# One-hot ring deepened from three slots to four, with the scratch and row buffers around it moved

A Trainium2 kernel in raw Bass, reviewed for correctness before it was run.

## The reference

~~~python
import numpy as np
import jax
import jax.numpy as jnp
def _softmax(x, axis=-1):
    return jax.nn.softmax(x, axis=axis)
def _gelu(x):
    return jax.nn.gelu(x, approximate=True)
def _silu(x):
    return jax.nn.silu(x)
def _sigmoid(x):
    return jax.nn.sigmoid(x)
def _layernorm(x, axis=-1, eps=1e-05):
    m = jnp.mean(x, axis=axis, keepdims=True)
    v = jnp.var(x, axis=axis, keepdims=True)
    return (x - m) / jnp.sqrt(v + eps)
def _scatter_add(tgt, idx, src, axis=0):
    return tgt.at[idx].add(src)
def _segment_sum(src, seg, n):
    return jax.ops.segment_sum(src, seg, n)
kernel_name = 'mk_gnn_preln_d2_gnn_r8_67fe4c'
def setup_inputs(seed: int=0):
    np.random.seed(seed)
    _w = jnp.asarray
    def _rec_inputs():
        import jax
        import jax.numpy as jnp
        _gk = jax.random.key(seed)
        x = -0.0002928 + 1 * jax.random.normal(jax.random.fold_in(_gk, 1), (1024, 512), jnp.float32)
        _s = jax.random.randint(jax.random.fold_in(_gk, 2), (16384,), 0, 1024, jnp.int32)
        _d = jax.random.randint(jax.random.fold_in(_gk, 3), (16384,), 0, 1024, jnp.int32)
        _loop = jnp.arange(1024, dtype=jnp.int32)
        src = jnp.concatenate([_s, _d, _loop])
        dst = jnp.concatenate([_d, _s, _loop])
        _o = jnp.argsort(dst, stable=True)
        src = src[_o]
        dst = dst[_o]
        return (x, src, dst)
    x, src, dst = _rec_inputs()
    def _L0_gnn_setup():
        import jax, jax.numpy as jnp
        import numpy as np
        NEG = -1000000.0
        key = jax.random.key(seed)
        ks = jax.random.split(key, 8)
        N, D_IN, D_Q, D_K, E = (1024, 512, 512, 512, 32768)
        s = 1.0 / np.sqrt(D_IN)
        return {'x': jax.random.normal(ks[0], (N, D_IN), dtype=jnp.float32), 'edge_index': jax.random.randint(ks[1], (2, E), 0, N, dtype=jnp.int64), 'Wq': jax.random.normal(ks[2], (D_IN, D_Q), dtype=jnp.float32) * s, 'bq': jax.random.normal(ks[3], (D_Q,), dtype=jnp.float32) * 0.01, 'Wk': jax.random.normal(ks[4], (D_IN, D_K), dtype=jnp.float32) * s, 'bk': jax.random.normal(ks[5], (D_K,), dtype=jnp.float32) * 0.01, 'Wv': jax.random.normal(ks[6], (D_IN, D_K), dtype=jnp.float32) * s, 'bv': jax.random.normal(ks[7], (D_K,), dtype=jnp.float32) * 0.01}
    _L0_gnn_all = _L0_gnn_setup()
    _L0_gnn_in = {k: v for k, v in _L0_gnn_all.items() if k in ('Wq', 'bq', 'Wk', 'bk', 'Wv', 'bv')}
    del _L0_gnn_all
    def _L1_gnn_setup():
        import jax, jax.numpy as jnp
        import numpy as np
        N = 6250
        DIM = 512
        E = 18750
        key = jax.random.key(seed)
        k_x, k_src, k_dst, k_w, k_b = jax.random.split(key, 5)
        x = jax.random.normal(k_x, (N, DIM), dtype=jnp.float32)
        src = jax.random.randint(k_src, (E,), 0, N)
        dst = jax.random.randint(k_dst, (E,), 0, N)
        edge_index = jnp.stack([src, dst], axis=0)
        bound = 1.0 / np.sqrt(DIM)
        W = jax.random.uniform(k_w, (DIM, DIM), minval=-bound, maxval=bound, dtype=jnp.float32)
        b = jax.random.uniform(k_b, (DIM,), minval=-bound, maxval=bound, dtype=jnp.float32)
        alpha = jnp.float32(0.5)
        return {'x': x, 'edge_index': edge_index, 'num_nodes': N, 'alpha': alpha, 'W': W, 'b': b}
    _L1_gnn_all = _L1_gnn_setup()
    _L1_gnn_in = {k: v for k, v in _L1_gnn_all.items() if k in ('alpha', 'W', 'b')}
    del _L1_gnn_all
    return {'x': x, 'src': src, 'dst': dst, 'L0_gnn_Wq': _L0_gnn_in['Wq'], 'L0_gnn_bq': _L0_gnn_in['bq'], 'L0_gnn_Wk': _L0_gnn_in['Wk'], 'L0_gnn_bk': _L0_gnn_in['bk'], 'L0_gnn_Wv': _L0_gnn_in['Wv'], 'L0_gnn_bv': _L0_gnn_in['bv'], 'L1_gnn_alpha': _L1_gnn_in['alpha'], 'L1_gnn_W': _L1_gnn_in['W'], 'L1_gnn_b': _L1_gnn_in['b']}
def reference(x, src, dst, L0_gnn_Wq, L0_gnn_bq, L0_gnn_Wk, L0_gnn_bk, L0_gnn_Wv, L0_gnn_bv, L1_gnn_alpha, L1_gnn_W, L1_gnn_b):
    import jax
    import jax.numpy as jnp
    def _L0_gnn_ref(x, edge_index, Wq, bq, Wk, bk, Wv, bv):
        import jax, jax.numpy as jnp
        import numpy as np
        NEG = -1000000.0
        q = x @ Wq + bq
        k = x @ Wk + bk
        v = x @ Wv + bv
        N = x.shape[0]
        adj = jnp.zeros((N, N), dtype=x.dtype).at[edge_index[0], edge_index[1]].set(1.0)
        a = q @ k.T / jnp.sqrt(jnp.asarray(q.shape[-1], dtype=x.dtype))
        a = a * adj + (1.0 - adj) * NEG
        attn = jax.nn.softmax(a, axis=-1)
        return attn @ v
    def _L1_gnn_ref(x, edge_index, num_nodes, alpha, W, b):
        import jax, jax.numpy as jnp
        import numpy as np
        N = 6250
        DIM = 512
        E = 18750
        src = edge_index[0]
        dst = edge_index[1]
        agg = jax.ops.segment_sum(x[src], dst, num_segments=num_nodes)
        deg = jax.ops.segment_sum(jnp.ones_like(dst, dtype=x.dtype), dst, num_segments=num_nodes)
        deg = jnp.maximum(deg, 1.0)
        agg = agg / deg[:, None]
        return x + alpha * (agg @ W.T + b)
    edge_index = jnp.stack([src, dst])
    h = jnp.maximum(_layernorm(x, axis=-1), 0.0)
    x = x + _L0_gnn_ref(h, edge_index, L0_gnn_Wq, L0_gnn_bq, L0_gnn_Wk, L0_gnn_bk, L0_gnn_Wv, L0_gnn_bv)
    h = jnp.maximum(_layernorm(x, axis=-1), 0.0)
    x = x + _L1_gnn_ref(h, edge_index, 1024, L1_gnn_alpha, L1_gnn_W, L1_gnn_b)
    return x
_drawn_inputs = setup_inputs
def setup_inputs(seed=0):
    import zlib
    import numpy as np
    out = dict(_drawn_inputs(seed))
    spreads = {}
    factors = {'L0_gnn_bq': 64.0, 'L0_gnn_bk': 64.0, 'L0_gnn_bv': 6.21, 'L1_gnn_b': 7.539}
    for name, (base, spread) in spreads.items():
        noise = np.random.default_rng([zlib.crc32(name.encode()), seed]).standard_normal(out[name].shape)
        drawn = base * np.exp(spread * noise) if base else spread * noise
        out[name] = jnp.asarray(drawn.astype(out[name].dtype))
    for name, factor in factors.items():
        out[name] = (out[name] * factor).astype(out[name].dtype)
    return out
~~~

## The kernel before

This version passed the check below.

Parts that the change does not touch are left out, as marked.

~~~python
import concourse.bass as bass
from concourse import mybir
from contextlib import ExitStack
from itertools import groupby
import math
F32 = mybir.dt.float32
F32R = mybir.dt.float32r
BF16 = mybir.dt.bfloat16
I32 = mybir.dt.int32
I8 = mybir.dt.int8
ALU = mybir.AluOpType
ACT = mybir.ActivationFunctionType
AX = mybir.AxisListType
P = 128
N, D, E = 1024, 512, 33792
NT = N // P
KD = D // P
ET = E // P
HALF = N // 2
NEG = -1.0e6
EPS = 1e-5
SCALE = 1.0 / float(D) ** 0.5
GRP = 64
NG = N // GRP
TPB = 33
EXACT = 4096
BATCH = 8
NB = ET // BATCH
RING = 3
STEP = 4
SLACK, DRIFT = 2.0, 6.0
def width(t):
    u = (BATCH * (t // BATCH) + BATCH / 2) / ET
    return 2 * math.ceil(SLACK + DRIFT * 2 * math.sqrt(u * (1 - u)) + STEP / 2)
WIN = max(width(t) for t in range(ET))
LAG = [i for i in range(1, TPB) if P * i // TPB - P * (i - 1) // TPB < STEP]
def window(t):
    i = t % TPB
    return min(max(P * (t // TPB) + STEP * i - sum(i >= a for a in LAG) + STEP // 2 - width(t) // 2, 0), N - width(t))
def pieces(t):
    w = window(t)
    return [(g, max(w, GRP * g), min(w + width(t), GRP * g + GRP)) for g in range(w // GRP, (w + width(t) - 1) // GRP + 1)]
assert P * max(sum(window(t) <= d < window(t) + width(t) for t in range(ET)) for d in range(N)) < EXACT
FIRST = {g: min(t for t in range(ET) if any(p[0] == g for p in pieces(t))) for g in range(NG)}
LAST = {g: max(t for t in range(ET) if any(p[0] == g for p in pieces(t))) for g in range(NG)}
PE_ORDER = ("Mk0 Mk1 c3 bb M0 c2 M1 c2 T0 M2 T1 M3 T2 T3 c3 G0 G1 G2 G3 c1 V0 T4 c3 V1 T5 c3 T6 V2 V3 T7 c3 V4 V5 c3 G4 G5 "
           "G6 c3 V6 c2 G7 c2 V7 c3")
ACT_ORDER = ("sum0 sum1 sq0 sum2 sq1 sq2 k0 sum3 rows0 M0 k1 sum4 M1 rows1 sq3 T0 rows2 M2 T1 rows3 k2 M3 T2 T3 wv0 k3 wv1 "
           "sum5 sq4 G0 sq5 rows4 G1 k4 sum6 G2 T4 sq6 rows5 k5 sum7 G3 rows6 k6 T5 sq7 V0 k7 V1 rows7 T6 k8 V2 T7 V3 k9 "
           "k10 V4 V5 G4 G5 G6 k11 V6 k12 G7 k13 k14 V7 k15")
DVE_ORDER = ("o7 bb o2 M0 o1 M1 T0 T1 M2 M3 T2 T3 o1 wv0 usum gsum wv1 o1 G0 o2 G1 o3 T4 G2 o1 G3 V0 o1 T5 o1 "
           "o1 V1 o1 T6 o1 V2 T7 V3 V4 o1 V5 o1 o1 G4 G5 G6 o2 V6 o4 G7 o1 V7")
POOL_ORDER = ("sum0 sum1 sum2 sq0 sq1 sum3 sq2 sum4 sq3 sum5 sq4 sq5 sum6 sq6 sum7 sq7")
WARM = 6
# ... lines 55 to 66 left out
PE_STEPS, ACT_STEPS, DVE_STEPS, POOL_STEPS = (steps(order) for order in (PE_ORDER, ACT_ORDER, DVE_ORDER, POOL_ORDER))
PROJ = [s for s in PE_STEPS if s[0] in ("M", "G", "V")]
NPROJ = len(PROJ)
def gnn_kernel(nc, x_d, src_d, dst_d, wqT_d, wkT_d, wk_d, wq_d, bqrow_d, bkrow_d, u_d, wv_d, wT_d, bq_d, bk_d, bv_d, b_d, alpha_d, out_d):
    with ExitStack() as ctx:
        ctx.enter_context(nc.sbuf_tensor("arena", [P, 53150], F32))
# ... lines 73 to 85 left out
                size *= s
            return place(name, shape, dt, region(size))
        KB = 1024
        r_hT, r_G, r_V, r_A = (region(32 * KB) for _ in range(4))
        r_x, r_W0, r_W2, r_W1, r_R = region(16 * KB), region(16 * KB), region(16 * KB), region(16 * KB), region(8 * KB)
        hT = [place("hT_hi", [P, KD, N], F32R, r_hT), place("hT_lo", [P, KD, N], F32R, r_hT + 16 * KB)]
        agT = [place("agT_hi", [P, KD, N], F32R, r_hT), place("agT_lo", [P, KD, N], F32R, r_hT + 16 * KB)]
        GT = [place("GT_hi", [P, NT, KD, P], F32R, r_G), place("GT_lo", [P, NT, KD, P], F32R, r_G + 16 * KB)]
        h2 = [place("h2_hi", [P, NT, D], F32R, r_G), place("h2_lo", [P, NT, D], F32R, r_G + 16 * KB)]
        wq_raw = place("wq_raw", [P, KD, D], F32, r_G + 24 * KB)
        wk_raw = place("wk_raw", [P, KD, D], F32, r_G + 8 * KB)
        wk_rows = place("wk_rows", [P, KD, D], F32, r_V + 16 * KB)
        wq_rows = place("wq_rows", [P, KD, D], F32, r_V + 24 * KB)
        bq_row, g_scr = (place(n, [P, D], F32, r_G + (16 + 2 * i) * KB) for i, n in enumerate(("bq_row", "g_scr")))
        V = [place("V_hi", [P, NT, D], F32R, r_V), place("V_lo", [P, NT, D], F32R, r_V + 16 * KB)]
        h1 = place("h1", [P, NT, D], F32, r_V)
        o_sb = place("o_sb", [P, NT, D], F32, r_V)
        A = place("A", [P, NT, N], F32R, r_A)
        A_f = A[:, :, :].bitcast(F32)
        A_i = A[:, :, :].bitcast(I32)
        R = place("R", [P, NT, N], I8, r_R)
        u_scr = place("u_scr", [P, D], F32, r_R + 2 * KB)
        bk_row = place("bk_row", [P, D], F32, r_R + 6 * KB)
        xs = place("xs", [P, NT, D], F32, r_x)
        wv = [place("wv_hi", [P, KD, D], F32R, r_W0), place("wv_lo", [P, KD, D], F32R, r_W0 + 8 * KB)]
        wv_raw = place("wv_raw", [P, KD, D], F32, r_W0 + 8 * KB)
        KEY = 1280
        iota_i = place("iota_i", [P, NT * WIN], I32, r_W2)
        win_i = place("win_i", [P, ET], I32, r_W2 + KEY)
        win0 = place("win0", [P, ET], F32, r_W2 + 2 * KEY)
        key_t = [place(f"key_t{i}", [P, ET], F32, r_W2 + (3 + i) * KEY) for i in range(3)]
        wide = place("wide", [P, ET], F32, r_W2 + 9 * KEY)
        win_f = place("win_f", [P, ET // TPB, TPB], F32, r_W2 + 10 * KEY)
        top_f = place("top_f", [P, ET], F32, r_W2 + 11 * KEY)
        stray = place("stray", [P, 2, ET], F32, r_V + 24 * KB)
        key_i = [place(f"key_i{i}", [P, ET], I32, r_W2 + (7 + i) * KEY) for i in range(2)]
        M = [place("M_hi", [P, KD, D], F32R, r_W2), place("M_lo", [P, KD, D], F32R, r_W2 + 8 * KB)]
        pr = [place(f"pr{i}", [P, N], F32, r_W0 + 4 * KB * i) for i in range(2)]
        pT = [[place(f"pT_hi{i}", [P, NT, P], F32R, r_W0 + (8 + 8 * i) * KB),
               place(f"pT_lo{i}", [P, NT, P], F32R, r_W0 + (12 + 8 * i) * KB)] for i in range(2)]
        h2f = [place(f"h2f{i}", [P, D], F32, r_W0 + (24 + 2 * i) * KB) for i in range(2)]
        r_st = [place(f"r_st{i}", [P, HALF], F32R, r_W0 + (24 + 2 * i) * KB) for i in range(2)]
        b_sb = place("b_sb", [P, D], F32, r_W0 + 28 * KB)
        bv_sb = place("bv_sb", [P, D], F32, r_W0 + 30 * KB)
        ohL = place("ohL", [P, RING, BATCH, P], BF16, r_W1)
        ohW = place("ohW", [P, RING, BATCH, NT * WIN], BF16, r_W1 + RING * BATCH * P * 2)
        iotaG = place("iotaG", [P, NT, GRP], F32, r_W1 + 13 * KB)
        iotaG0 = place("iotaG0", [P, NT, GRP], F32, r_R + 4 * KB)
        iotaL = place("iotaL", [P, P], BF16, r_W1 + 15 * KB)
        genL = place("genL", [P, 2, P], BF16, r_W1)
        genW = place("genW", [P, 2, NT * GRP], BF16, r_W1 + 1 * KB)
        gen0 = place("gen0", [P, NT * GRP], BF16, r_W1 + 3 * KB)
        gen_key = place("gen_key", [P, ET], F32, r_W1 + 4 * KB)
        gen_i = place("gen_i", [P, ET], I32, r_W1 + 6 * KB)
        gen_lo = place("gen_lo", [P, ET], F32, r_W1 + 8 * KB)
        gen_R = place("gen_R", [P, N], F32R, r_W1 + 6 * KB)
        wt = [place("wt_hi", [P, KD, D], F32R, r_W1), place("wt_lo", [P, KD, D], F32R, r_W1 + 8 * KB)]
        wt_raw = place("wt_raw", [P, KD, D], F32, r_W1 + 8 * KB)
        r_e = region(4 * ET * 4)
        src_i, dst_i = (place(n, [P, ET], I32, r_e + 4 * ET * i) for i, n in enumerate(("src_i", "dst_i")))
        lo_b, key_b = (place(n, [P, ET, 2], BF16, r_e + 4 * ET * (2 + i)) for i, n in enumerate(("lo_b", "key_b")))
        dsum = place("dsum", [P, N], F32R, r_e)
        u_sb = place("u_sb", [P, D], F32, r_e + 2 * 4 * ET)
        iotaW = small("iotaW", [P, NT * WIN], BF16)
        ident, ones_r = small("ident", [P, P], F32), small("ones_r", [P, P], F32R)
        bqk = small("bqk", [P, 2, KD], F32)
        bqk_s = small("bqk_s", [P, 2, KD], F32)
        bprod, g0 = small("bprod", [P, KD + 2], F32), small("g0", [P, KD], F32)
        u_col = small("u_col", [P, KD], F32)
# ... lines 155 to 166 left out
        bank = [ctx.enter_context(nc.psum_tensor(f"bank{i}", [P, 512], F32)) for i in range(8)]
        def sem(name):
            return ctx.enter_context(nc.semaphore(name))
# ... lines 170 to 213 left out
        def _(sp):
# ... lines 215 to 233 left out
            sp.wait_ge(strays, 2)
            sp.dma_start(wq_rows[:, :, :], wq_d.rearrange("(p k) n -> p k n", k=KD)).then_inc(ld_u, 16)
            sp.dma_start(bk_row[:, :], bkrow_d.partition_broadcast(P)).then_inc(ld_u, 16)
            sp.wait_ge(u_dots, KD)
            sp.dma_start(u_d.rearrange("(p k) -> p k", k=KD), u_col[:, :]).then_inc(u_out, 16)
# ... lines 239 to 252 left out
        def _(pool):
# ... lines 254 to 258 left out
            nc.gpsimd.memset(f(ones_r[:, :]), 1.0).then_inc(consts, 1)
            nc.gpsimd.iota(iota_i[:, 0:NT * WIN], [[1, NT * WIN]], base=0, channel_multiplier=0).then_inc(consts, 1)
            nc.gpsimd.memset(deg_g[:, :], 0.0)
            nc.gpsimd.iota(win_i[:, :], [[P, ET // TPB], [STEP, TPB]], base=STEP // 2 - 1, channel_multiplier=0).then_inc(consts, 1)
# ... lines 263 to 266 left out
            link(nc.gpsimd.iota(iotaG0[:, :, :].bitcast(I32), [[N, NT], [1, GRP]], base=0, channel_multiplier=0))
            nc.gpsimd.tensor_copy(iotaG0[:, :, :], iotaG0[:, :, :].bitcast(I32)).then_inc(consts, 1)
            def minus_mean(t):
                pool.wait_ge(summed, t + 1 )
                nc.gpsimd.tensor_scalar(nmean[:, t:t + 1], xsum[:, t:t + 1], -1.0 / D, None, ALU.mult).then_inc(centred, 1)
            def inverse_deviation(layer, t):
                link(nc.gpsimd.tensor_tensor(rstd[:, layer, t:t + 1], var_e[:, layer, t:t + 1], nhalf[:, :], ALU.pow))
            def norm0(t):
                pool.wait_ge(squared, t + 1 )
                link(nc.gpsimd.tensor_scalar(var_e[:, 0, t:t + 1], xsq[:, t:t + 1], 1.0 / D, EPS, ALU.mult, ALU.add))
                inverse_deviation(0, t)
                nc.gpsimd.tensor_tensor(nmr[:, 0, t:t + 1], nmean[:, t:t + 1], rstd[:, 0, t:t + 1], ALU.mult).then_inc(normed, 1)
            def norm1(layer, t):
                pool.wait_ge(stats, t + 1)
                link(nc.gpsimd.tensor_scalar(var_e[:, layer, t:t + 1], mv[:, t, 1:2], EPS, None, ALU.add))
                inverse_deviation(layer, t)
                nc.gpsimd.tensor_scalar(nmr[:, layer, t:t + 1], mv[:, t, 0:1], rstd[:, layer, t:t + 1], -1.0,
                                        ALU.mult, ALU.mult).then_inc(normed, 1)
            def add_bv(t):
                pool.wait_ge(renormed, t + 1)
# ... lines 287 to 289 left out
            link(nc.gpsimd.tensor_scalar(bqk_s[:, :, :], bqk[:, :, :], SCALE, None, ALU.mult))
            nc.gpsimd.tensor_tensor(bprod[:, 0:KD], bqk_s[:, 0, :], bqk[:, 1, :], ALU.mult).then_inc(vec_ready, 1)
            for step, n in POOL_STEPS:
                if step == "sum":
# ... lines 294 to 296 left out
            def fill(i):
# ... lines 298 to 304 left out
                nc.gpsimd.tensor_scalar(pr[i % 2][:, :], pr[i % 2][:, :], 0.0, negc[:, i:i + 1],
                                        ALU.mult, ALU.add).then_inc(filled, 1)
            pool.wait_ge(bb_kept, 1)
            pool.wait_ge(proj, NPROJ)
# ... lines 309 to 328 left out
        def _(act):
# ... lines 330 to 337 left out
            def norm_relu(layer, t, out):
                act.wait_ge(normed, layer * NT + t + 1)
                nc.scalar.activation(out, xs[:, t, :], ACT.Relu, bias=nmr[:, layer, t:t + 1],
                                     scale=rstd[:, layer, t:t + 1]).then_inc(relu, 1)
            act.wait_ge(consts, 2)
            nc.scalar.activation(iotaL[:, :], iota_i[:, 0:P], ACT.Copy).then_inc(tables, 1)
            nc.scalar.activation(iotaW[:, :], iota_i[:, 0:NT * WIN], ACT.Copy, bias=1.0).then_inc(tables, 1)
            act.wait_ge(src_low, 1)
            nc.scalar.activation(lo_b[:, :, :], bcast(key_i[0][:, :], 2, 2), ACT.Copy).then_inc(tables, 1)
# ... lines 347 to 351 left out
            for step, n in ACT_STEPS:
# ... lines 353 to 371 left out
                elif step == "k":
                    act.wait_ge(oh_used, LAST[n] // BATCH + 1)
                    nc.scalar.activation(A[:, :, n * GRP:(n + 1) * GRP], bank[n % 2][:, :].rearrange("p (h d) -> p h d", h=NT),
                                         ACT.Copy).then_inc(count_kept, 1)
                elif step in ("M", "G", "V"):
# ... lines 377 to 379 left out
                    if step == "M":
                        nc.scalar.activation(M[0][:, n, :], ps[:, :], ACT.Copy, scale=SCALE).then_inc(proj_hi, 1)
                    elif step == "G":
                        half, m = n // KD, n % KD
# ... lines 384 to 390 left out
            def rows_once_more(t):
                if t >= 2:
                    act.wait_ge(dots, t - 1)
                nc.scalar.activation(h2f[t % 2][:, :], xs[:, t, :], ACT.Relu, bias=nmr[:, 0, t:t + 1],
                                     scale=rstd[:, 0, t:t + 1]).then_inc(renormed, 1)
            act.wait_ge(proj, proj_index(("G", NT - 1)) + 1)
            rows_once_more(0)
# ... lines 398 to 432 left out
        def _(dve):
# ... lines 434 to 438 left out
            def edge_keys():
                runs = [list(r) for _, r in groupby(range(ET), width)]
                for r in runs:
                    ins = nc.vector.memset(wide[:, r[0]:r[-1] + 1], float(width(r[0])))
                link(ins)
                dve.wait_ge(consts, 3)
                nc.vector.tensor_scalar(top_f[:, :], wide[:, :], -1.0, float(N - 1), ALU.mult, ALU.add)
                link(nc.vector.scalar_tensor_tensor(out=win_f[:, :, :].rearrange("p a b -> p (a b)"), in0=wide[:, :], scalar=-0.5,
                                                    in1=win_i[:, :], op0=ALU.mult, op1=ALU.add))
                for a in LAG:
                    link(nc.vector.tensor_scalar(win_f[:, :, a:TPB], win_f[:, :, a:TPB], -1.0, None, ALU.add))
                link(nc.vector.scalar_tensor_tensor(out=win0[:, :], in0=win_f[:, :, :].rearrange("p a b -> p (a b)"), scalar=-1.0,
                                                    in1=top_f[:, :], op0=ALU.max, op1=ALU.min))
                dve.wait_ge(ld_edges, 32)
                nc.vector.tensor_scalar(key_i[0][:, :], src_i[:, :], P - 1, None, ALU.bitwise_and).then_inc(src_low, 1)
                nc.vector.tensor_scalar(key_i[1][:, :], src_i[:, :], N - P, None, ALU.bitwise_and)
                link(nc.vector.tensor_tensor(key_t[0][:, :], dst_i[:, :], win0[:, :], ALU.subtract))
                link(nc.vector.scalar_tensor_tensor(out=key_t[1][:, :], in0=key_i[1][:, :], scalar=1.0 / P, in1=wide[:, :],
                                                    op0=ALU.mult, op1=ALU.mult))
                nc.vector.tensor_tensor(key_b[:, :, :], bcast(key_t[1][:, :], 2, 2), bcast(key_t[0][:, :], 2, 2), ALU.add)
                nc.vector.tensor_tensor(key_t[2][:, :], key_t[0][:, :], wide[:, :], ALU.subtract).then_inc(past, 1)
                dve.wait_ge(tables, 3)
                dve.wait_ge(past, 1)
            def one_hots(a, b):
                for q in range(a, b):
                    if q >= RING:
                        dve.wait_ge(oh_used, q - RING + 1)
                    tiles = slice(BATCH * q, BATCH * q + BATCH)
                    nc.vector.tensor_tensor(ohL[:, q % RING, :, :].rearrange("p b (m two) -> p b m two", two=2),
                                            bcast(iotaL[:, :].rearrange("p (m two) -> p m two", two=2), 1, BATCH),
                                            bcast(lo_b[:, tiles, :], 2, P // 2), ALU.is_equal)
                    row = NT * width(BATCH * q)
                    nc.vector.tensor_tensor(
                        ohW[:, q % RING, :, 0:row].rearrange("p b (m two) -> p b m two", two=2),
                        bcast(iotaW[:, 0:row].rearrange("p (m two) -> p m two", two=2), 1, BATCH),
                        bcast(key_b[:, tiles, :], 2, row // 2), ALU.is_equal).then_inc(oh_ready, 1)
            def row_stats(t):
                link(nc.vector.bn_stats(bn[:, t, :], xs[:, t, :]))
                nc.vector.bn_aggr(mv[:, t, :], bn[:, t, :]).then_inc(stats, 1)
            def stats0(t):
                if t % 2 == 0:
                    dve.wait_ge(ld_x[t // 2], 16)
                row_stats(t)
            def split_lo(n, hl, raw):
                dve.wait_ge(w_hi, n)
                nc.vector.tensor_tensor(hl[1][:, :, :], raw[:, :, :], f(hl[0][:, :, :]), ALU.subtract).then_inc(w_lo, 1)
            edge_keys()
            for step, n, *to in DVE_STEPS:
                if step == "count":
                    one_hots(n, to[0])
                elif step == "bb":
                    dve.wait_ge(bb_ps, 1)
                    nc.vector.tensor_scalar(flag[:, :], bank[7][:, KD:KD + 1], 0.5, None, ALU.is_ge).then_inc(flag_ready, 1)
                    nc.vector.tensor_scalar(windowed[:, :], bank[7][:, KD:KD + 1], 0.5, None, ALU.is_lt)
                    nc.vector.tensor_reduce(bb[:, :], bank[7][:, 0:KD], AX.X, ALU.add).then_inc(bb_kept, 1)
                elif step == "gsum":
                    dve.wait_ge(ld_g, 32)
                    for m in range(KD):
                        if m:
                            dve.wait_ge(g_dots, m)
                        nc.vector.tensor_tensor_reduce(
                            out=g_scr[:, :], in0=wk_rows[:, m, :], in1=bq_row[:, :], scale=SCALE, scalar=0.0, op0=ALU.mult,
                            op1=ALU.add, accum_out=g0[:, m:m + 1]).then_inc(g_kept if m == KD - 1 else g_dots, 1)
                elif step == "usum":
                    dve.wait_ge(ld_u, 32)
                    for m in range(KD):
                        if m:
                            dve.wait_ge(u_dots, m)
                        nc.vector.tensor_tensor_reduce(
                            out=u_scr[:, :], in0=wq_rows[:, m, :], in1=bk_row[:, :], scale=SCALE, scalar=0.0, op0=ALU.mult,
                            op1=ALU.add, accum_out=u_col[:, m:m + 1]).then_inc(u_dots, 1)
                elif step == "wv":
                    dve.wait_ge(w_hi, n + 1)
                    ks = slice(2 * n, 2 * n + 2)
                    nc.vector.tensor_tensor(wv[1][:, ks, :], wv_raw[:, ks, :], f(wv[0][:, ks, :]),
                                            ALU.subtract).then_inc(wv_lo, 1)
                elif step == "T":
                    dve.wait_ge(hT_hi, n + 1)
                    hi = hT[0][:, :, n * P:(n + 1) * P]
                    nc.vector.tensor_tensor(hT[1][:, :, n * P:(n + 1) * P],
                                            bank[6 + n % 2][:, :].rearrange("p (k c) -> p k c", k=KD), f(hi),
                                            ALU.subtract).then_inc(hT_lo, 1)
                else:
                    i = proj_index((step, n))
                    ps = bank[2 + i % 4]
                    dve.wait_ge(proj_hi, i + 1)
                    if step == "M":
                        ins = nc.vector.scalar_tensor_tensor(out=M[1][:, n, :], in0=ps[:, :], scalar=SCALE,
                                                             in1=f(M[0][:, n, :]), op0=ALU.mult, op1=ALU.subtract)
                    elif step == "G":
                        half, m = n // KD, n % KD
# ... lines 530 to 536 left out
            def degree_columns(out, b, done):
                for j in range(NT):
                    if j:
                        dve.wait_ge(done, j)
                    nc.vector.tensor_tensor_reduce(
                        out=diag_d[:, :], in0=bank[b + j // 4][:, j % 4 * P:(j % 4 + 1) * P], in1=ident[:, :], scale=1.0,
                        scalar=0.0, op0=ALU.mult, op1=ALU.add, accum_out=out[:, j:j + 1]).then_inc(done, 1)
                dve.wait_ge(done, NT)
            def inverse_degrees():
# ... lines 546 to 548 left out
                link(nc.vector.scalar_tensor_tensor(out=deg[:, :], in0=deg[:, :], scalar=windowed[:, :], in1=deg_g[:, :],
                                                    op0=ALU.mult, op1=ALU.add))
                link(nc.vector.tensor_scalar(deg[:, :], deg[:, :], 1.0, None, ALU.max))
                link(nc.vector.reciprocal(rdeg[:, :], deg[:, :]))
                nc.vector.tensor_scalar(rdeg[:, :], rdeg[:, :], alpha[:, :], None, ALU.mult).then_inc(rdeg_ready, 1)
            def dot(t):
                dve.wait_ge(renormed, t + 1)
                nc.vector.tensor_tensor_reduce(
                    out=h2f[t % 2][:, :], in0=h2f[t % 2][:, :], in1=u_sb[:, :], scale=1.0, scalar=0.0, op0=ALU.mult, op1=ALU.add,
                    accum_out=c_f[:, t:t + 1]).then_inc(dots, 1)
            dve.wait_ge(u_back, 16)
# ... lines 560 to 564 left out
            with dve.If(general > 0):
# ... lines 566 to 572 left out
                nc.vector.scalar_tensor_tensor(out=gen_key[:, :], in0=gen_i[:, :], scalar=float(N) / P, in1=dst_i[:, :],
                                               op0=ALU.mult, op1=ALU.add).then_inc(gen_prep, 1)
                nc.vector.memset(dbad[:, :], 0.0).then_inc(gen_R_s, 1)
                dve.wait_ge(gen_prep, 4)
                dve.wait_ge(consts, 6)
                nc.vector.tensor_copy(iotaG[:, :, :], iotaG0[:, :, :]).then_inc(gen_prep, 1)
                dve.wait_ge(gen_prep, 5)
                with dve.Fori(0, NG) as g:
                    with dve.Fori(0, (ET // 2)) as q:
                        dve.wait_ge(gen_used, g * (ET // 2) + q + 1)
                        for u in range(2):
                            nc.vector.tensor_scalar(genL[:, u, :], iotaL[:, :], gen_lo[:, bass.ds(2 * q + u, 1)], None,
                                                    ALU.is_equal)
                            last = nc.vector.tensor_scalar(genW[:, u, :], iotaG[:, :, :].rearrange("p h d -> p (h d)"),
                                                           gen_key[:, bass.ds(2 * q + u, 1)], None, ALU.is_equal)
                        last.then_inc(gen_ready, 1)
                    nc.vector.tensor_scalar(iotaG[:, :, :], iotaG[:, :, :], float(GRP), None, ALU.add).then_inc(gen_iota, 1)
                    dve.wait_ge(gen_ps, g + 1)
                    got = bank[0][:, :].rearrange("p (h d) -> p h d", h=NT)
                    nc.vector.tensor_copy(A[:, :, bass.ds(g * GRP, GRP)], got).then_inc(gen_A, 1)
                    dve.wait_ge(gen_A, g + 1)
                    nc.vector.tensor_tensor(R[:, :, bass.ds(g * GRP, GRP)], got, A_f[:, :, bass.ds(g * GRP, GRP)],
                                            ALU.subtract).then_inc(gen_R_s, 1)
                    dve.wait_ge(gen_iota, g + 1)
# ... lines 597 to 607 left out
            for i in range(NT + 2):
# ... lines 609 to 634 left out
                if i >= 2:
# ... lines 636 to 640 left out
                    nc.vector.scalar_tensor_tensor(out=xs[:, j, :], in0=bank[6 + j % 2][:, :], scalar=rinv[:, j:j + 1],
                                                   in1=xs[:, j, :], op0=ALU.mult, op1=ALU.add).then_inc(x2_ready, 1)
                    dve.wait_ge(x2_ready, j + 1)
                    row_stats(j)
# ... lines 645 to 665 left out
            dve.wait_ge(rdeg_ready, 1)
            for n, (j, cols) in enumerate(OUT):
                dve.wait_ge(res2_ready, j + 1)
                dve.wait_ge(out_ps, n + 1)
                nc.vector.scalar_tensor_tensor(out=o_sb[:, j, cols], in0=bank[OUT_BANK[n]][:, cols], scalar=rdeg[:, j:j + 1],
                                               in1=xs[:, j, cols], op0=ALU.mult, op1=ALU.add).then_inc(out_ready, 1)
        @block.tensor
        def _(pe):
            mm = nc.tensor.matmul
            pe.wait_ge(consts, 1)
            for _ in range(WARM):
                mm(bank[7][:, :].rearrange("p (r c) -> p r c", r=4), ones_r[:, :], bcast(ones_r[:, :], 1, 4), start=True, stop=True)
            def product(out, lhs, rhs, pairs, first, final):
                for k, (a, b) in enumerate(pairs):
                    mm(out, lhs[0][a], rhs[0][b], start=(first and k == 0), stop=False)
                    mm(out, lhs[0][a], rhs[1][b], start=False, stop=False)
                    last = mm(out, lhs[1][a], rhs[0][b], start=False, stop=(final and k == len(pairs) - 1))
                return last
            def three_pass(out, lhs, rhs, pairs):
                return product(out, lhs, rhs, pairs, True, True)
            def term(out, lhs, rhs, pairs, first=False, final=False):
                for k, (a, b) in enumerate(pairs):
                    last = mm(out, lhs[a], rhs[b], start=(first and k == 0), stop=(final and k == len(pairs) - 1))
                return last
            def count(a, b):
                for q in range(a, b):
                    pe.wait_ge(oh_ready, q + 1)
                    for u in range(BATCH):
                        t = BATCH * q + u
                        w = window(t)
                        for g, c0, c1 in pieces(t):
                            if FIRST[g] == t and g >= 2:
                                pe.wait_ge(count_kept, g - 1)
                            out = bank[g % 2][:, :].rearrange("p (h d) -> p h d", h=NT)[:, :, c0 - g * GRP:c1 - g * GRP]
                            row = ohW[:, q % RING, u, 0:NT * width(t)].rearrange("p (h d) -> p h d", h=NT)
                            last = mm(out, ohL[:, q % RING, u, :], row[:, :, c0 - w:c1 - w],
                                      start=(FIRST[g] == t), stop=(LAST[g] == t), skip_group_check=True)
                    last.then_inc(oh_used, 1)
            def degrees(rows, b, first, stop):
                for n, row in enumerate(rows):
                    last = mm(bank[b][:, :], ones_r[:, :], row, start=(first and n == 0),
                              stop=stop and n == len(rows) - 1, skip_group_check=True)
                return last
            every = slice(None)
            def cols(k, m, width=P):
                return (every, k, slice(m * width, (m + 1) * width))
            for step, n, *to in PE_STEPS:
                if step == "count":
                    count(n, to[0])
                elif step == "bb":
                    pe.wait_ge(vec_ready, 1)
                    pe.wait_ge(strays, 2)
                    mm(bank[7][:, 0:KD + 1], f(ones_r[:, :]), bprod[:, 0:KD + 1], start=True, stop=False, skip_group_check=True)
                    mm(bank[7][:, KD:KD + 1], f(ones_r[:, :]), bprod[:, KD + 1:KD + 2], start=False, stop=True,
                       skip_group_check=True).then_inc(bb_ps, 1)
                elif step == "T":
                    pe.wait_ge(relu, n + 1)
# ... lines 723 to 728 left out
                    for k in range(KD):
                        last = nc.tensor.transpose(bank[6 + n % 2][:, k * P:(k + 1) * P], h1[:, n, k * P:(k + 1) * P],
                                                   ident[:, :])
                    last.then_inc(hT_ps, 1)
                elif step == "Mk":
                    parts = [(m, slice(0, D), True) for m in range(KD)]
                    if n == 0:
                        pe.wait_ge(ld_wq_first, 16)
                        pe.wait_ge(ld_wk_first, 16)
                        for m in range(2):
                            mm(bank[2 + m][:, 0:2 * P], wq_raw[:, 0, m * P:(m + 1) * P], wk_raw[:, 0, 0:2 * P], start=True,
                               stop=False, skip_group_check=True)
                        parts[0:2] = [(m, slice(2 * P, D), False) for m in range(2)]
                    pe.wait_ge(ld_wq[n], 16)
                    pe.wait_ge(ld_wk[n], 16)
                    for m, part, fresh in parts:
                        mm(bank[2 + m][:, part], wq_raw[:, n, m * P:(m + 1) * P], wk_raw[:, n, part],
                           start=(fresh and n == 0), stop=False, skip_group_check=True)
                elif step == "M":
                    for k in (2, 3):
                        if n == 0:
                            pe.wait_ge(ld_wq[k], 16)
                            pe.wait_ge(ld_wk[k], 16)
                        last = mm(bank[2 + n][:, :], wq_raw[:, k, n * P:(n + 1) * P], wk_raw[:, k, :], start=False,
                                  stop=(k == 3), skip_group_check=True)
                    last.then_inc(proj, 1)
                elif step in ("G", "V"):
                    i = proj_index((step, n))
# ... lines 757 to 759 left out
                    if step == "G":
# ... lines 761 to 769 left out
                        if m == 0:
                            pe.wait_ge(hT_lo, 4 * (half + 1))
                        last = term(ps[:, :], M[0], hT[1], blocks, final=True)
                    else:
                        blocks = [(cols(k, n), cols(k, 0, D)) for k in range(KD)]
# ... lines 775 to 781 left out
                        pe.wait_ge(hT_lo, n + 1)
                        last = term(ps[:, :], hT[1], wv[0], blocks, final=True)
                    last.then_inc(proj, 1)
            def scores(i):
                for q in range(2):
# ... lines 787 to 796 left out
            with pe.If(general > 0):
                pe.wait_ge(count_kept, NG)
                pe.wait_ge(gen_prep, 4)
                mm(bank[0][:, 0:P], gen0[:, 0:P], gen0[:, 0:P], start=True, stop=True).then_inc(gen_used, 1)
                with pe.Fori(0, NG) as g:
                    pe.wait_ge(gen_R_s, g + 1)
                    mm(bank[0][:, :], gen0[:, 0:P], gen0[:, :], start=True, stop=False, skip_group_check=True)
                    with pe.Fori(0, (ET // 2)) as q:
                        pe.wait_ge(gen_ready, g * (ET // 2) + q + 1)
                        for u in range(2):
                            last = mm(bank[0][:, :], genL[:, u, :], genW[:, u, :], start=False, stop=False,
                                      skip_group_check=True)
                        last.then_inc(gen_used, 1)
                    mm(bank[0][:, :], gen0[:, 0:P], gen0[:, :], start=False, stop=True,
                       skip_group_check=True).then_inc(gen_ps, 1)
# ... lines 812 to 814 left out
                for h in range(NT):
                    pe.wait_ge(gen_stage, h + 1)
                    for q in range(2):
                        last = degrees([gen_R[:, q * HALF:(q + 1) * HALF]], 6 + q, False, h == NT - 1)
                    last.then_inc(gen_deg, 1)
            def aggregate(rows, groups):
                for h in rows:
# ... lines 822 to 827 left out
                    for n in groups:
# ... lines 829 to 833 left out
                        if h == NT - 1:
                            last.then_inc(agg_ps, 1)
            for i in range(NT + 2):
                if 2 <= i < NT:
                    scores(i)
                if 1 <= i <= NT:
# ... lines 840 to 843 left out
                    for q in range(2):
                        if j >= 1:
                            pe.wait_ge(pT_lo, 2 * (j - 1) + q + 1)
                        for b in range(4):
                            c = (4 * q + b) * P
                            last = nc.tensor.transpose(bank[q][:, b * P:(b + 1) * P], pr[j % 2][:, c:c + P], ident[:, :])
                        last.then_inc(pT_ps, 1)
                if i >= 2:
                    j = i - 2
# ... lines 853 to 868 left out
            with pe.If(general > 0):
                for k in range(2 * NT):
                    half, h = k // NT, k % NT
                    pe.wait_ge(agg_stage, k + 1)
                    for m in range(KD):
                        for hl in range(2):
                            last = mm(bank[AGG_BANK[half * KD + m]][:, :], h2[hl][:, h, m * P:(m + 1) * P],
                                      r_st[k % 2][:, :], start=False, stop=False, skip_group_check=True)
                    last.then_inc(agg_used, 1)
            aggregate(range(NT - 1, NT), range(0, KD))
            aggregate(range(NT - 2, NT), range(KD, 2 * KD))
# ... lines 880 to 887 left out
OUT = [(j, slice(0, D)) for j in range(NT - 1)] + [(NT - 1, slice(0, D // 2)), (NT - 1, slice(D // 2, D))]
OUT_BANK = [2 + n % 4 for n in range(NT)] + [0]
AGG_BANK = [2, 3, 4, 5, 0, 1, 6, 7]
def kernel(**inputs):
# ... lines 892 to 910 left out
    for name, a in layout.items():
        a = _np.ascontiguousarray(a)
        arrays[f"in_{name}"] = a
        if name == "wv":
            args.append(nc.dram_tensor("u_dram", (D,), _mybir.dt.float32).ap())
        args.append(nc.dram_tensor(f"in_{name}", a.shape, _mybir.dt.from_np(a.dtype), kind="ExternalInput").ap())
    out = nc.dram_tensor("out_dram", (N, D), _mybir.dt.float32, kind="ExternalOutput").ap()
# ... lines 918 to 921 left out
~~~

## The change

The one-hot tiles that VectorE builds and TensorE consumes get a fourth ring slot, so that VectorE can run further ahead of the counting matmuls. The fourth slot lives in the idle residual region `r_R`, and each slot becomes its own pair of tensors. To free that space, `bk_row` moves into an unused part of `r_G`, `iotaG0` moves up behind the slot, and the `u` dot products share the scratch tile already used by the `g` dot products.

~~~diff
--- before.py
+++ after.py
@@ -25,9 +25,9 @@
 TPB = 33
 EXACT = 4096
 BATCH = 8
 NB = ET // BATCH
-RING = 3
+RING = 4
 STEP = 4
 SLACK, DRIFT = 2.0, 6.0
 def width(t):
     u = (BATCH * (t // BATCH) + BATCH / 2) / ET
@@ -103,10 +103,9 @@
         A = place("A", [P, NT, N], F32R, r_A)
         A_f = A[:, :, :].bitcast(F32)
         A_i = A[:, :, :].bitcast(I32)
         R = place("R", [P, NT, N], I8, r_R)
-        u_scr = place("u_scr", [P, D], F32, r_R + 2 * KB)
-        bk_row = place("bk_row", [P, D], F32, r_R + 6 * KB)
+        bk_row = place("bk_row", [P, D], F32, r_G + 20 * KB)
         xs = place("xs", [P, NT, D], F32, r_x)
         wv = [place("wv_hi", [P, KD, D], F32R, r_W0), place("wv_lo", [P, KD, D], F32R, r_W0 + 8 * KB)]
         wv_raw = place("wv_raw", [P, KD, D], F32, r_W0 + 8 * KB)
         KEY = 1280
@@ -126,12 +125,14 @@
         h2f = [place(f"h2f{i}", [P, D], F32, r_W0 + (24 + 2 * i) * KB) for i in range(2)]
         r_st = [place(f"r_st{i}", [P, HALF], F32R, r_W0 + (24 + 2 * i) * KB) for i in range(2)]
         b_sb = place("b_sb", [P, D], F32, r_W0 + 28 * KB)
         bv_sb = place("bv_sb", [P, D], F32, r_W0 + 30 * KB)
-        ohL = place("ohL", [P, RING, BATCH, P], BF16, r_W1)
-        ohW = place("ohW", [P, RING, BATCH, NT * WIN], BF16, r_W1 + RING * BATCH * P * 2)
+        SLOT = BATCH * P * 2 + BATCH * NT * WIN * 2
+        slots = [r_W1 + i * SLOT for i in range(RING - 1)] + [r_R]
+        ohL = [place(f"ohL{i}", [P, BATCH, P], BF16, a) for i, a in enumerate(slots)]
+        ohW = [place(f"ohW{i}", [P, BATCH, NT * WIN], BF16, a + BATCH * P * 2) for i, a in enumerate(slots)]
         iotaG = place("iotaG", [P, NT, GRP], F32, r_W1 + 13 * KB)
-        iotaG0 = place("iotaG0", [P, NT, GRP], F32, r_R + 4 * KB)
+        iotaG0 = place("iotaG0", [P, NT, GRP], F32, r_R + SLOT)
         iotaL = place("iotaL", [P, P], BF16, r_W1 + 15 * KB)
         genL = place("genL", [P, 2, P], BF16, r_W1)
         genW = place("genW", [P, 2, NT * GRP], BF16, r_W1 + 1 * KB)
         gen0 = place("gen0", [P, NT * GRP], BF16, r_W1 + 3 * KB)
@@ -463,14 +464,14 @@
                 for q in range(a, b):
                     if q >= RING:
                         dve.wait_ge(oh_used, q - RING + 1)
                     tiles = slice(BATCH * q, BATCH * q + BATCH)
-                    nc.vector.tensor_tensor(ohL[:, q % RING, :, :].rearrange("p b (m two) -> p b m two", two=2),
+                    nc.vector.tensor_tensor(ohL[q % RING][:, :, :].rearrange("p b (m two) -> p b m two", two=2),
                                             bcast(iotaL[:, :].rearrange("p (m two) -> p m two", two=2), 1, BATCH),
                                             bcast(lo_b[:, tiles, :], 2, P // 2), ALU.is_equal)
                     row = NT * width(BATCH * q)
                     nc.vector.tensor_tensor(
-                        ohW[:, q % RING, :, 0:row].rearrange("p b (m two) -> p b m two", two=2),
+                        ohW[q % RING][:, :, 0:row].rearrange("p b (m two) -> p b m two", two=2),
                         bcast(iotaW[:, 0:row].rearrange("p (m two) -> p m two", two=2), 1, BATCH),
                         bcast(key_b[:, tiles, :], 2, row // 2), ALU.is_equal).then_inc(oh_ready, 1)
             def row_stats(t):
                 link(nc.vector.bn_stats(bn[:, t, :], xs[:, t, :]))
@@ -504,9 +505,9 @@
                     for m in range(KD):
                         if m:
                             dve.wait_ge(u_dots, m)
                         nc.vector.tensor_tensor_reduce(
-                            out=u_scr[:, :], in0=wq_rows[:, m, :], in1=bk_row[:, :], scale=SCALE, scalar=0.0, op0=ALU.mult,
+                            out=g_scr[:, :], in0=wq_rows[:, m, :], in1=bk_row[:, :], scale=SCALE, scalar=0.0, op0=ALU.mult,
                             op1=ALU.add, accum_out=u_col[:, m:m + 1]).then_inc(u_dots, 1)
                 elif step == "wv":
                     dve.wait_ge(w_hi, n + 1)
                     ks = slice(2 * n, 2 * n + 2)
@@ -696,10 +697,10 @@
                         for g, c0, c1 in pieces(t):
                             if FIRST[g] == t and g >= 2:
                                 pe.wait_ge(count_kept, g - 1)
                             out = bank[g % 2][:, :].rearrange("p (h d) -> p h d", h=NT)[:, :, c0 - g * GRP:c1 - g * GRP]
-                            row = ohW[:, q % RING, u, 0:NT * width(t)].rearrange("p (h d) -> p h d", h=NT)
-                            last = mm(out, ohL[:, q % RING, u, :], row[:, :, c0 - w:c1 - w],
+                            row = ohW[q % RING][:, u, 0:NT * width(t)].rearrange("p (h d) -> p h d", h=NT)
+                            last = mm(out, ohL[q % RING][:, u, :], row[:, :, c0 - w:c1 - w],
                                       start=(FIRST[g] == t), stop=(LAST[g] == t), skip_group_check=True)
                     last.then_inc(oh_used, 1)
             def degrees(rows, b, first, stop):
                 for n, row in enumerate(rows):
~~~

## The check

The check is the build for the chip, then a run in the instruction-level simulator with its race detector on. The run must end, and the outputs must be finite and agree with the reference within bounds. The ways it can end:

A. it passes
B. a data race: two accesses to the same memory (SBUF, PSUM or DRAM) that nothing orders, a PSUM bank conflict among them
C. a semaphore race: a wait that different increments can meet, or an increment or clear that is not ordered with a wait and can change what the wait sees
D. deadlock or hang: instructions wait on each other for ever, whether the build finds the cycle, the simulator stops, or the run times out
E. NaN or inf turns up in an output or on the way
F. wrong values: finite, but they differ from the reference by more than the check allows
G. a read of memory that was never written or still holds another tile's data, or an access out of bounds
H. the build refuses the kernel: no space, an operand or instruction that the hardware rules do not allow, or a check of the builder such as low-precision accumulation
I. the chip stops the program with an error

## The review, before the run

**Sizes.** `width` peaks at batch 16, where u = 0.5: 2·ceil(2+6+2) = 20, so `WIN` = 20. `SLOT` = 8·128·2 + 8·160·2 = 4608 bytes. Three slots end at 13824 in `r_W1`, the same end as the old layout and below `iotaL` at 15360. The 512-byte overlap with `iotaG` at 13 KB existed before and is used only in the general branch. In `r_R`, slot 3 takes 0..4608 and `iotaG0` takes 4608..6656, inside 8192. Safe.

**Ring counts.** The `o` steps sum to 33 and the `c` steps sum to 33, which is `NB`. The producer waits `oh_used >= q - RING + 1`, so q = 4 waits for 1 before it reuses slot 0. TensorE waits `oh_ready >= q + 1`. Both sides index `q % RING`. A deeper ring only loosens these waits, so no new cycle appears.

**Slot 3 against `R`.** `R` is visibly written only in the general branch, after `dve.wait_ge(gen_ps, g + 1)`. TensorE raises that after all its counts in program order. `iotaG0` is copied out, with a wait on `gen_prep`, before the first `R` write. Safe.

**`bk_row` at `r_G` + 20..22 KB.** `wk_raw` holds 8..16, `bq_row` 16..18, `g_scr` 18..20 and `wq_raw` 24..32, so the DMA lands in free bytes. `GT_lo` and `h2_lo` cover it later. The G steps come after `usum` and `gsum` in `DVE_ORDER`. The self-waits on `g_dots` inside `gsum` prove that the earlier `usum` reads have finished. Safe.

**Shapes and values.** The new `ohL[q % RING][:, :, :]` and `ohW[q % RING][:, :, 0:row]` views have the same dims as before. The product left in the scratch is never read; only `accum_out` matters. Numerics are unchanged.

**`g_scr`, the place that deserves the least trust.** `usum` now writes `out=g_scr[:, :]` four times, and `gsum` follows at once in `DVE_ORDER` and writes the same 2 KB four times. Inside each loop the rewrite is guarded: `dve.wait_ge(u_dots, m)` and `dve.wait_ge(g_dots, m)`, both under `if m`.

Those waits exist for the scratch, because inputs are read-only and each `accum_out` goes to its own column. `degree_columns` guards `diag_d` the same way. `dot(t)`, which alternates two `h2f` buffers, has no such wait on its immediate predecessor. So the kernel treats an unsynchronised rewrite by the same engine as a hazard. The Trainium skill's VectorE page also warns that the pipeline drain is not a data-visibility fence.

At the seam the guard is missing. `usum` with m = 3 raises `u_dots` to 4, and only `sp.wait_ge(u_dots, KD)` waits for that value. `gsum` with m = 0 skips its wait and has only `dve.wait_ge(ld_g, 32)`. That semaphore counts the loads of `wk_rows` and `bq_row`, which have no reason to depend on `u_dots`. Their regions are free early, and a tuned queue would issue them before SP blocks on `u_dots`.

Before the change the two loops wrote `u_scr` and `g_scr`, so the seam needed nothing. Now two writes to one tile have no wait between them. A `dve.wait_ge(u_dots, KD)` ahead of `gsum`, or a separate scratch, would close it.

Two things could save it. The hidden SP lines might issue the `ld_g` loads after the `u_dots` wait, or the detector might accept in-order writes on one engine. Silicon would probably give right values, since nobody reads the scratch.

Chances: A 0.25, B 0.66, C 0.02, D 0.01, E 0.01, F 0.02, G 0.01, H 0.02, I 0.00.

Forecast: B

## The result

The version failed with a data race.

~~~text
RaceCondition: Single-core race (core 0)
WRITE(g_scr_62) without proper synchronization with prior op WRITE(g_scr_62) which is DVE instruction #63, but this WRITE is only synchronized with DVE instructions through #62.
Prior Instruction I-833 : DVE TENSOR_TENSOR_REDUCE wait:S[u_dots]>=3 out=[dt.float32@g_scr_62_set:[[512, 128], [1, 512]], dt.float32@u_col_134_set+3:[[4, 128], [1, 1]]] in=[dt.float32@wq_rows_60_set+1536:[[2048, 128], [1, 512]], dt.float32@bk_row_69_set:[[512, 128], [1, 512]], 0, 0.044194173824159216] isa_opcode=174 verify=True op_name=TENSOR_TENSOR_REDUCE rd1_en=True subdim=0 shape=CustomDveShape.TTSS imm2=0.0 row=1 perf_max=0 stateful=False 
Current Instruction I-835 : DVE TENSOR_TENSOR_REDUCE wait:S[ld_g]>=32 out=[dt.float32@g_scr_62_set:[[512, 128], [1, 512]], dt.float32@g0_133_set:[[4, 128], [1, 1]]] in=[dt.float32@wk_rows_59_set:[[2048, 128], [1, 512]], dt.float32@bq_row_61_set:[[512, 128], [1, 512]], 0, 0.044194173824159216] isa_opcode=174 verify=True op_name=TENSOR_TENSOR_REDUCE rd1_en=True subdim=0 shape=CustomDveShape.TTSS imm2=0.0 row=1 perf_max=0 stateful=False 
~~~

## The repair

A later version passed the same check. Against the failing version:

~~~diff
--- before.py
+++ after.py
@@ -98,18 +98,19 @@
         wq_rows = place("wq_rows", [P, KD, D], F32, r_V + 24 * KB)
         bq_row, g_scr = (place(n, [P, D], F32, r_G + (16 + 2 * i) * KB) for i, n in enumerate(("bq_row", "g_scr")))
         V = [place("V_hi", [P, NT, D], F32R, r_V), place("V_lo", [P, NT, D], F32R, r_V + 16 * KB)]
         h1 = place("h1", [P, NT, D], F32, r_V)
         o_sb = place("o_sb", [P, NT, D], F32, r_V)
         A = place("A", [P, NT, N], F32R, r_A)
         A_f = A[:, :, :].bitcast(F32)
         A_i = A[:, :, :].bitcast(I32)
         R = place("R", [P, NT, N], I8, r_R)
+        u_scr = place("u_scr", [P, D], F32, r_G + 22 * KB)
         bk_row = place("bk_row", [P, D], F32, r_G + 20 * KB)
         xs = place("xs", [P, NT, D], F32, r_x)
         wv = [place("wv_hi", [P, KD, D], F32R, r_W0), place("wv_lo", [P, KD, D], F32R, r_W0 + 8 * KB)]
         wv_raw = place("wv_raw", [P, KD, D], F32, r_W0 + 8 * KB)
         KEY = 1280
         iota_i = place("iota_i", [P, NT * WIN], I32, r_W2)
         win_i = place("win_i", [P, ET], I32, r_W2 + KEY)
         win0 = place("win0", [P, ET], F32, r_W2 + 2 * KEY)
         key_t = [place(f"key_t{i}", [P, ET], F32, r_W2 + (3 + i) * KEY) for i in range(3)]
@@ -500,19 +501,19 @@
                         nc.vector.tensor_tensor_reduce(
                             out=g_scr[:, :], in0=wk_rows[:, m, :], in1=bq_row[:, :], scale=SCALE, scalar=0.0, op0=ALU.mult,
                             op1=ALU.add, accum_out=g0[:, m:m + 1]).then_inc(g_kept if m == KD - 1 else g_dots, 1)
                 elif step == "usum":
                     dve.wait_ge(ld_u, 32)
                     for m in range(KD):
                         if m:
                             dve.wait_ge(u_dots, m)
                         nc.vector.tensor_tensor_reduce(
-                            out=g_scr[:, :], in0=wq_rows[:, m, :], in1=bk_row[:, :], scale=SCALE, scalar=0.0, op0=ALU.mult,
+                            out=u_scr[:, :], in0=wq_rows[:, m, :], in1=bk_row[:, :], scale=SCALE, scalar=0.0, op0=ALU.mult,
                             op1=ALU.add, accum_out=u_col[:, m:m + 1]).then_inc(u_dots, 1)
                 elif step == "wv":
                     dve.wait_ge(w_hi, n + 1)
                     ks = slice(2 * n, 2 * n + 2)
                     nc.vector.tensor_tensor(wv[1][:, ks, :], wv_raw[:, ks, :], f(wv[0][:, ks, :]),
                                             ALU.subtract).then_inc(wv_lo, 1)
                 elif step == "T":
                     dve.wait_ge(hT_hi, n + 1)
                     hi = hT[0][:, :, n * P:(n + 1) * P]
~~~

## Which parts matter

Each of these was run through the same check:

- only the part of the repair at lines 107 to 107 (from `bk_row = place("bk_row", [P, D], F32, r_G + 20 * KB)`) of the failing version: failed with a data race, as before

## Why

**The fault.** The change deleted `u_scr` and let both dot-product loops write the same scratch. `usum` now has `out=g_scr[:, :], in0=wq_rows[:, m, :], in1=bk_row[:, :]`, and `gsum` already had `out=g_scr[:, :], in0=wk_rows[:, m, :], in1=bq_row[:, :]`. `DVE_ORDER` places `usum gsum` next to each other, so the last write of one loop is followed at once by the first write of the other.

Within each loop the rewrite is ordered: `usum` runs `dve.wait_ge(u_dots, m)` and `gsum` runs `dve.wait_ge(g_dots, m)`. Both stand under `if m:`, so the first trip of each loop has no such wait. While each loop had its own tile, that first trip had no earlier write in the pair to wait for. With one shared tile it does.

**How the message arises.** The prior instruction carries `wait:S[u_dots]>=3` and accumulates into `u_col_134_set+3`, so it is `usum` with m = 3. It raises `u_dots` from 3 to 4. The current instruction carries `wait:S[ld_g]>=32` and accumulates into `g0_133_set` with no offset, so it is `gsum` with m = 0.

The last wait of VectorE on its own progress was `u_dots >= 3`, which covers `usum` up to m = 2. That agrees with "only synchronized with DVE instructions through #62", where #63 is the m = 3 write. Of the code printed, only `sp.wait_ge(u_dots, KD)` waits for the value 4, and that is on another engine. The report also shows that `ld_g` brings no knowledge of #63 with it.

**The repair.** Two lines belong together. `u_scr = place("u_scr", [P, D], F32, r_G + 22 * KB)` creates a separate 2 KB tile, and `out=u_scr[:, :]` in `usum` uses it. The bytes 22..24 KB of `r_G` lie between `bk_row` (20..22) and `wq_raw` (24..32), and `g_scr` keeps 18..20. The two loops no longer write any common byte, so there is nothing left to order between them. This removes the fault rather than silencing the check.

The declaration alone was run and still failed with a data race, as it must: nothing writes the new tile, and `usum` still writes `g_scr`. The `out=` line alone was not run; by reading, it would name a variable that no longer exists.

The old address could not simply come back. `u_scr` sat at `r_R + 2 * KB`, and ring slot 3 now holds bytes 0..4608 of `r_R`.

The four-slot ring, the split `ohL` and `ohW` tensors, the new place of `bk_row` and that of `iotaG0` are not part of the racing pair, though the fourth slot took the bytes where `u_scr` had been. The repair leaves them as they were, and that version passed.

A `dve.wait_ge(u_dots, KD)` before the first `gsum` instruction, keeping one scratch, should also order the pair (not run).

**Not settled.** The failing run stopped at the race, so it does not show what values it would have produced.

## On a chip

Probably only the checker objects: by the printed code the product in `g_scr` is never read, and the used sums go through `accum_out` into `u_col` and `g0`, so either order of the two writes would leave the same results. The Trainium skill's page "VectorE: DVE Perf Modes" measures stale reads between consecutive VectorE instructions without a semaphore, but nothing shown measures two such writes to one tile, and no chip run is shown.

## The review in hindsight

The review was right, in both the letter and the place. The deciding step was to look at the seam between the loops instead of inside them: "`usum` with m = 3 raises `u_dots` to 4, and only `sp.wait_ge(u_dots, KD)` waits for that value. `gsum` with m = 0 skips its wait". The tool named exactly that pair of instructions.

Its two reservations, late `ld_g` loads and a detector that accepts in-order writes on one engine, are both closed by the report. The `ld_g` wait is shown on the current instruction and still leaves it synchronised only through #62, and both instructions are on VectorE.

One step was left thin. "The self-waits on `g_dots` inside `gsum` prove that the earlier `usum` reads have finished" rests on VectorE finishing in order, since `g_dots` is raised by `gsum` instructions and not by `usum`. The review did not say so. The tool's counting "through #62" fits that reading, and the repaired version passed with `bk_row` in the same place.

## What to carry to other kernels

When two loops are made to share a scratch tile, check the last write of the first loop against the first write of the second. Waits guarded by `if m:` order the trips inside a loop and leave the first trip bare. Here the race detector counted two unsynchronised VectorE writes to one SBUF tile as a race, although the printed code never reads the data. Give each loop its own bytes, as the repair did, when a few free kilobytes can be found, and check that every other user of those bytes is ordered with the loop.
